# A change to a kernel

A Trainium2 kernel in Tile for eight cores. Each change is traced through the code before it is run; then its result is given, and at the end why.

## The inputs

From the reference program:

~~~python
kernel_name = 'mk_pixart_seq_d2_seqx_r4_7b0447'
~~~

The reference program's inputs, by name, type and shape, before any split over the cores:

~~~text
x: bfloat16 [8, 112, 256]
ctx_1024: bfloat16 [8, 375, 256]
cond_1024: bfloat16 [8, 256]
L0_xcond_Wq: bfloat16 [256, 256]
L0_xcond_bq: bfloat16 [256]
L0_xcond_Wkv: bfloat16 [256, 512]
L0_xcond_bkv: bfloat16 [512]
L0_xcond_Wp: bfloat16 [256, 256]
L0_xcond_bp: bfloat16 [256]
L0_xcond_Wss_q: bfloat16 [256, 512]
L0_xcond_bss_q: bfloat16 [512]
L0_xcond_Wss_kv: bfloat16 [256, 512]
L0_xcond_bss_kv: bfloat16 [512]
L1_xcond_ada_w: bfloat16 [256, 1536]
L1_xcond_ada_b: bfloat16 [1536]
L1_xcond_qkv_w: bfloat16 [256, 768]
L1_xcond_qkv_b: bfloat16 [768]
L1_xcond_self_o_w: bfloat16 [256, 256]
L1_xcond_self_o_b: bfloat16 [256]
L1_xcond_norm2_g: bfloat16 [256]
L1_xcond_norm2_b: bfloat16 [256]
L1_xcond_q_w: bfloat16 [256, 256]
L1_xcond_q_b: bfloat16 [256]
L1_xcond_kv_w: bfloat16 [256, 512]
L1_xcond_kv_b: bfloat16 [512]
L1_xcond_cross_o_w: bfloat16 [256, 256]
L1_xcond_cross_o_b: bfloat16 [256]
L1_xcond_mlp_w1: bfloat16 [256, 1024]
L1_xcond_mlp_b1: bfloat16 [1024]
L1_xcond_mlp_w2: bfloat16 [1024, 256]
L1_xcond_mlp_b2: bfloat16 [256]
~~~

## The kernel

This version passes the check below.

~~~python
from concourse import mybir, bass
ACT = mybir.ActivationFunctionType
ALU = mybir.AluOpType
ET = mybir.EngineType
F32 = mybir.dt.float32
F32R = mybir.dt.float32r
BF = mybir.dt.bfloat16
I32 = mybir.dt.int32
T = 112
C = 256
KP = [128, 128, 119]
NH = 16
L_MIN = 1e-30
L_MAX = 1e35
FILL = {0: 4400, 16: 224, 18: 48, 28: 992}
D = 16
def input_shard_spec():
    b = ("core_a", "core_b", "hbm")
    return {"x": (b, None, None), "ctx_1024": (b, None, None), "cond_1024": (b, None)}
def kernel(tc, ins, outs):
    nc = tc.nc
    out = outs[0]
    V, A, G, PE, SP = nc.vector, nc.scalar, nc.gpsimd, nc.tensor, nc.sync
    engines = {ET.PE, ET.Activation, ET.DVE, ET.Pool, ET.SP}
    with tc.sbuf_pool(name="c", bufs=1) as c, tc.psum_pool(name="ps", bufs=1) as pp:
        res = c.tile([128, C], BF, name="res")
        with tc.manual_schedule(engines=engines):
            flag, exact = body(tc, ins, c, pp, res)
            bad = nc.values_load(flag[0:1, 0:1], min_val=0, max_val=1)
            with tc.If(bad > 0, preferred_fallthrough_block=False):
                exact()
        every = c.tile([128, 8, C], BF, name="every")
        H = C // 2
        with tc.collective(replica_groups=[list(range(8))], shared_outs=[every[:]], sems=2) as cc:
            n = [cc.remote_dma_broadcast_einops(every[0:T, :, h * H:(h + 1) * H], res[0:T, h * H:(h + 1) * H],
                                                remote_sem=cc.sems[h], repeat="R p f -> S p R f") for h in range(2)]
            for h in range(2):
                cc.wait_inc(cc.sems[h], n[h], acquire=[every[:]])
        nc.sync.dma_start(out=out[:, :, :].rearrange("b t c -> t b c"), in_=every[0:T])
def body(tc, ins, c, pp, res):
    nc = tc.nc
    V, A, G, SP = nc.vector, nc.scalar, nc.gpsimd, nc.sync
    def sb(name, shape, dt=BF):
        return c.tile(shape, dt, name=name)
    def sc(dt=F32):
        return pp.tile([128, 2, 512] if dt == F32 else [128, 2, 1024], dt, name="sc", tag="sc", bufs=2)
    def bank(tag, dt=F32):
        return pp.tile([128, 512] if dt == F32 else [128, 1024], dt, name=tag, tag=tag)
    def misc(dt=F32):
        return bank("misc", dt)
    def wt(key, name, lo=0, hi=None, kt=2):
        n = (hi or ins[key].shape[1]) - lo
        t = sb(name, [128, kt, n])
        return t, ins[key][:, lo:lo + n].rearrange("(k p) n -> p k n", p=128)
    def wload(eng, *a, **kw):
        t, src = wt(*a, **kw)
        eng.dma_start(out=t[:], in_=src)
        return t
    def wload_perm(eng, key, name):
        t = sb(name, [128, 2, C])
        w = ins[key][:, :].rearrange("(hf g r) n -> hf r g n", hf=2, g=2)
        for hf in range(2):
            eng.dma_start(out=t[hf * 64:(hf + 1) * 64, :, :], in_=w[hf])
        return t
    wz = sb("wz", [128, 256])
    V.memset(wz[:].bitcast(F32), 0.0)
    spare = [None, False]
    seq = [0]
    def use_spare(bank_, fresh=0):
        spare[0], spare[1] = bank_, fresh
    def keep_clock():
        n = FILL.get(seq[0], 0)
        seq[0] += 1
        while n > 0 and spare[0] is not None:
            k = min(n, 256)
            nc.tensor.matmul(spare[0][:, 256:256 + k], lhsT=wz[:, 0:128], rhs=wz[:, 0:k], start=spare[1] > 0, stop=True, skip_group_check=True)
            spare[1] = 0
            n -= k
        if spare[1] == 1:
            spare[1] = 0
    class Filled:
        def matmul(self, *a, **kw):
            keep_clock()
            return nc.tensor.matmul(*a, **kw)
        def transpose(self, *a, **kw):
            keep_clock()
            return nc.tensor.transpose(*a, **kw)
    PE = Filled()
    ctx = sb("ctx", [128, 3, C])
    x = sb("x", [128, C])
    condc = sb("condc", [128, 2])
    Bc0 = sb("Bc0", [128, 128])
    Bc1 = sb("Bc1", [128, 128])
    B0 = sb("B0", [128, 2 * C])
    B = sb("B", [128, 4096])
    V.memset(ctx[96:128, 2, :], 0.0)
    V.memset(Bc0[:], 0.0)
    V.memset(B0[:].bitcast(F32), 0.0)
    V.memset(Bc1[:], 0.0)
    Bc2 = sb("Bc2", [128, 128])
    V.memset(Bc2[:], 0.0)
    SP.dma_start(out=ctx[:, 0:2, :], in_=ins["ctx_1024"][0, 0:256, :].rearrange("(t p) c -> p t c", p=128))
    with nc.allow_non_contiguous_dma(reason="column load of cond"):
        A.dma_start(out=condc[:], in_=ins["cond_1024"][0, :].rearrange("(n p) -> p n", p=128))
    A.preload_act_table_set("natural_log_exp_and_others")
    A.dma_start(out=x[0:T, :], in_=ins["x"][0, :, :])
    A.dma_start(out=ctx[0:119, 2, :], in_=ins["ctx_1024"][0, 256:375, :])
    wss_kvs = wload(SP, "L0_xcond_Wss_kv", "wss_kvs", 0, 256)
    wss_q = wload(SP, "L0_xcond_Wss_q", "wss_q")
    wk0 = wload(SP, "L0_xcond_Wkv", "wk0", 0, 256)
    wq0 = wload(SP, "L0_xcond_Wq", "wq0")
    wss_kvb = wload(SP, "L0_xcond_Wss_kv", "wss_kvb", 256, 512)
    wv0 = wload(SP, "L0_xcond_Wkv", "wv0", 256, 512)
    for r, key, lo, hi in ((0, "L1_xcond_ada_b", 0, 1536), (12, "L0_xcond_bkv", 256, 512), (14, "L1_xcond_qkv_b", 512, 768),
                           (16, "L1_xcond_kv_b", 256, 512)):
        SP.dma_start(out=Bc2[r:r + (hi - lo) // 128, :], in_=ins[key][lo:hi].rearrange("(n p) -> n p", p=128))
    ada = wload(SP, "L1_xcond_ada_w", "ada")
    wp0 = wload_perm(SP, "L0_xcond_Wp", "wp0")
    qkv1 = wload(SP, "L1_xcond_qkv_w", "qkv1")
    so1 = wload_perm(SP, "L1_xcond_self_o_w", "so1")
    kv2 = wload(SP, "L1_xcond_kv_w", "kv2")
    q2 = wload(SP, "L1_xcond_q_w", "q2")
    co2 = wload_perm(SP, "L1_xcond_cross_o_w", "co2")
    w1 = wload(SP, "L1_xcond_mlp_w1", "w1")
    w2 = wload(SP, "L1_xcond_mlp_w2", "w2", kt=8)
    def chunks(dst, r, key, lo, hi):
        n = (hi - lo) // 128
        G.dma_start(out=dst[r:r + n, :], in_=ins[key][lo:hi].rearrange("(n p) -> n p", p=128))
    def row(dst, o, key, lo, hi):
        G.dma_start(out=dst[0:1, o:o + hi - lo], in_=ins[key][lo:hi].rearrange("(o n) -> o n", o=1))
    chunks(Bc0, 4, "L0_xcond_bss_kv", 0, 512)
    chunks(Bc0, 0, "L0_xcond_bss_q", 0, 512)
    ident = sb("ident", [128, 128])
    G.memset(ident[:], 0.0)
    G.affine_select(out=ident[:], in_=ident[:], compare_op=ALU.not_equal, fill=1.0, base=0,
                    pattern=[[-1, 128]], channel_multiplier=1)
    pi = sb("pi", [128, 1], I32)
    G.iota(pi[:], pattern=[[0, 1]], base=0, channel_multiplier=1)
    row(B0, 0, "L0_xcond_bq", 0, 256)
    mask = sb("mask", [128, 2], F32)
    mask2 = sb("mask2", [128, 2, T], F32)
    odd = sb("odd", [128, 1], I32)
    oddf = sb("oddf", [128, 1], F32)
    row(B0, 256, "L0_xcond_bp", 0, 256)
    r_qkv1, r_ada, r_o1, r_q2, r_v2, r_o2, r_m2, r_b1 = 0, 768, 1792, 2048, 2304, 2560, 2816, 3072
    r_g1, r_g2 = r_ada, r_ada + 768
    e0 = sb("e0", [128, 128])
    V.memset(e0[:], 0.0)
    V.memset(e0[0:1, :], 1.0)
    eps5 = sb("eps5", [128, 1], F32)
    eps6 = sb("eps6", [128, 1], F32)
    V.memset(eps5[:], 1e-5)
    V.memset(eps6[:], 1e-6)
    one0 = sb("one0", [128, 4], F32)
    V.memset(one0[:, 0:2], 1.0)
    V.memset(one0[:, 2:4], 0.0)
    hT = sb("hT", [128, 2, 128])
    OT = sb("OT", [128, 2, 128])
    h1 = sb("h1", [128, 8, 128])
    ones = sb("ones", [128, 1])
    V.memset(ones[:], 1.0)
    V.memset(hT[:, :, T:128], 0.0)
    V.memset(OT[:, :, T:128], 0.0)
    V.memset(h1[:, :, T:128], 0.0)
    Pt = [sb(f"P{i}", [128, 912]) for i in range(6)]
    for p in Pt:
        V.memset(p[:, 896:912], 0.0)
    KT0 = sb("KT0", [128, 2, 384])
    KT1 = sb("KT1", [128, 2, 128])
    KT2 = sb("KT2", [128, 2, 384])
    V.memset(KT1[:, :, T:128], 0.0)
    sel = sb("sel", [128, 2, 192])
    V.memset(sel[:], 0.0)
    Vt = [sb("V0", [128, 3, NH, 17]), sb("V1", [128, 1, NH, 17]), sb("V2", [128, 3, NH, 17])]
    for v in Vt:
        V.memset(v[:, :, :, 16:17], 1.0)
    def hd(a):
        return a.rearrange("p (h d) -> p h d", d=D)
    def ln_small(mvt, eps, n, name):
        lv = sb(name + "l", [128, 1], F32)
        r = sb(name + "r", [128, 1], F32)
        A.activation(lv[0:n, :], mvt, ACT.Ln, bias=eps[0:n, :])
        A.activation(r[0:n, :], lv[0:n, :], ACT.Exp, scale=-0.5)
        return r
    st = sb("st", [128, 4, 6], F32)
    mv = sb("mv", [128, 4, 2], F32)
    cn = sb("cn", [128, 3, C])
    ec = sb("ec", [128, 2], F32)
    silu = sb("silu", [128, 2])
    xn = sb("xn", [128, C])
    m_kv = sb("m_kv", [128, 4], F32)
    m_q = sb("m_q", [128, 4], F32)
    wk0s = sb("wk0s", [128, 2, C])
    wv0s = sb("wv0s", [128, 2, C])
    cnT = sb("cnT", [128, 2, 3, 128])
    ctT = sb("ctT", [128, 2, 3, 128])
    def ctx_tr(ps, src, t):
        for k in range(2):
            PE.transpose(ps[:, k * 128:(k + 1) * 128], src[:, t, k * 128:(k + 1) * 128], ident[:])
    def v2(ps):
        return ps[:, 0:256].rearrange("p (k n) -> p k n", k=2)
    def modcols(o, w, cols, Bc, r0, ncol):
        for j in range(ncol):
            for k in range(2):
                PE.matmul(o[:, j:j + 1], lhsT=w[:, k, cols + j * 128:cols + (j + 1) * 128], rhs=silu[:, k:k + 1],
                          start=(j == 0 and k == 0), stop=False, skip_group_check=True)
        PE.matmul(o, lhsT=Bc[:], rhs=ident[:, r0:r0 + ncol], start=False, stop=True, skip_group_check=True)
    def cnorm(t):
        V.tensor_scalar(cn[:, t, :], ctx[:, t, :], mv[:, t, 0:1], rs[t][:], op0=ALU.subtract, op1=ALU.mult)
    rs = [None] * 3
    A.activation(ec[:], condc[:], ACT.Exp, scale=-1.0)
    V.bn_stats(st[:, 0, :], ctx[:, 0, :])
    V.tensor_scalar(ec[:], ec[:], 1.0, None, op0=ALU.add)
    V.bn_stats(st[0:T, 3, :], x[0:T, :])
    V.bn_aggr(mv[:, 0, :], st[:, 0, :])
    V.tensor_scalar(odd[:], pi[:], 4, 1, op0=ALU.logical_shift_right, op1=ALU.bitwise_and)
    G.tensor_copy(oddf[:], odd[:])
    G.tensor_scalar(mask[:, 0:1], oddf[:], -0.25, 0.25, op0=ALU.mult, op1=ALU.add)
    G.tensor_scalar(mask[:, 1:2], oddf[:], 0.25, None, op0=ALU.mult)
    for e in range(2):
        G.tensor_copy(mask2[:, e, :], mask[:, e:e + 1].to_broadcast([128, T]))
    for gp in range(2):
        G.tensor_copy(sel[:, gp, 64:128], ident[:, gp * 64:(gp + 1) * 64])
    G.memset(B[:].bitcast(F32), 0.0)
    row(B, r_qkv1, "L1_xcond_qkv_b", 0, 768)
    row(B, r_ada, "L1_xcond_ada_b", 512, 1536)
    row(B, r_o1, "L1_xcond_self_o_b", 0, 256)
    chunks(Bc1, 12, "L1_xcond_norm2_g", 0, 256)
    chunks(Bc1, 14, "L1_xcond_norm2_b", 0, 256)
    row(B, r_q2, "L1_xcond_q_b", 0, 256)
    row(B, r_o2, "L1_xcond_cross_o_b", 0, 256)
    row(B, r_m2, "L1_xcond_mlp_b2", 0, 256)
    row(B, r_b1, "L1_xcond_mlp_b1", 0, 1024)
    V.reciprocal(ec[:], ec[:])
    V.bn_aggr(mv[0:T, 3, :], st[0:T, 3, :])
    V.tensor_tensor(silu[:], ec[:], condc[:], op=ALU.mult)
    rs[0] = ln_small(mv[:, 0, 1:2], eps5, 128, "c0")
    rx = ln_small(mv[0:T, 3, 1:2], eps5, T, "cx")
    mods = misc()
    use_spare(mods, 1)
    mods2 = bank("X")
    modcols(mods[:, 0:2], wss_kvs, 0, Bc0, 4, 2)
    modcols(mods2[:, 0:4], wss_q, 0, Bc0, 0, 4)
    V.bn_stats(st[:, 1, :], ctx[:, 1, :])
    cnorm(0)
    V.tensor_scalar(m_kv[:, 0:2], mods[:, 0:2], 1.0, None, op0=ALU.add)
    V.tensor_scalar(wk0s[:, 0, :], wk0[:, 0, :], m_kv[:, 0:1], None, op0=ALU.mult)
    A.activation(wk0s[:, 1, :], wk0[:, 1, :], ACT.Copy, scale=m_kv[:, 1:2])
    V.tensor_scalar(xn[0:T, :], x[0:T, :], mv[0:T, 3, 0:1], rx[0:T, :], op0=ALU.subtract, op1=ALU.mult)
    use_spare(bank("av1"), 2)
    tr0 = bank("av0", BF)
    ctx_tr(tr0, cn, 0)
    V.tensor_tensor(m_q[:], mods2[:, 0:4], one0[:], op=ALU.add)
    V.bn_aggr(mv[:, 1, :], st[:, 1, :])
    px = [bank("av1", BF), sc(BF)]
    spare[0] = None
    for k in range(2):
        PE.transpose(px[k][:, 0:T] if k == 0 else px[k][:, 0, 0:T], xn[0:T, k * 128:(k + 1) * 128], ident[0:T, 0:T])
    A.activation(cnT[:, :, 0, :], v2(tr0), ACT.Copy)
    V.tensor_scalar(hT[:, 0, 0:T], px[0][:, 0:T], m_q[:, 0:1], m_q[:, 2:3], op0=ALU.mult, op1=ALU.add)
    A.activation(hT[:, 1, 0:T], px[1][:, 0, 0:T], ACT.Identity, scale=m_q[:, 1:2], bias=m_q[:, 3:4])
    rs[1] = ln_small(mv[:, 1, 1:2], eps5, 128, "c1")
    def kmm(ps, w, c0, src, t):
        for hf in range(2):
            for k in range(2):
                PE.matmul(ps[:, hf * 128:(hf + 1) * 128], lhsT=w[:, k, c0 + hf * 128:c0 + (hf + 1) * 128], rhs=src[:, k, t, :],
                          start=(k == 0), stop=(k == 1))
    qbds = [sb(f"qbd{i}", [128, 2, 2, T]) for i in range(3)]
    qbd = qbds[0]
    def q_pre(q, brow, o, w=None, sh=None):
        for hf in range(2):
            PE.matmul(q[hf], lhsT=brow[:, o + hf * 128:o + (hf + 1) * 128], rhs=e0[:, 0:T], start=True, stop=False,
                      skip_group_check=True)
            if w is not None:
                for k in range(2):
                    PE.matmul(q[hf], lhsT=w[:, k, hf * 128:(hf + 1) * 128], rhs=sh[:, k, 0:T],
                              start=False, stop=False, skip_group_check=True)
    def q_main(q, w):
        for hf in range(2):
            for k in range(2):
                PE.matmul(q[hf], lhsT=w[:, k, hf * 128:(hf + 1) * 128], rhs=hT[:, k, 0:T],
                          start=False, stop=(k == 1), skip_group_check=True)
    def q_evac0(q):
        V.tensor_tensor(qbd[:, 0, :, :], q[0].unsqueeze(1).to_broadcast([128, 2, T]), mask2[:], op=ALU.mult)
    def q_evac1(q, eng=None):
        if eng is None:
            for e in range(2):
                A.activation(qbd[:, 1, e, :], q[1], ACT.Copy, scale=mask[:, e:e + 1])
        else:
            V.tensor_tensor(qbd[:, 1, :, :], q[1].unsqueeze(1).to_broadcast([128, 2, T]), mask2[:], op=ALU.mult)
    qfull = [None]
    def qtiles():
        qfull[0] = misc()
        return [qfull[0][:, 0:T], sc()[:, 0, 0:T]]
    kps = bank("av0")
    kmm(kps, wk0s, 0, cnT, 0)
    V.tensor_copy(KT0[:, :, 0:128], v2(kps))
    q = qtiles()
    q_pre(q, B0, 0)
    use_spare(bank("X"), 2)
    q_main(q, wq0)
    tr2 = bank("av1", BF)
    q_evac0(q)
    q_evac1(q)
    cnorm(1)
    V.bn_stats(st[:, 2, :], ctx[:, 2, :])
    V.bn_aggr(mv[:, 2, :], st[:, 2, :])
    rs[2] = ln_small(mv[:, 2, 1:2], eps5, 128, "c2")
    X = None
    xstate = [True]
    def xadd(pairs):
        for l, r in pairs:
            PE.matmul(X[:, 0:C], lhsT=l, rhs=r, start=xstate[0], stop=True, skip_group_check=True)
            xstate[0] = False
    def bcast(src, name):
        t = sb(name, [128, 2, 128])
        V.tensor_copy(t[:], src.unsqueeze(2).to_broadcast([128, 2, 128]))
        return t
    O = sb("O", [128, C])
    recs = sb("recs", [128, 3, 2, 8], F32)
    lim = sb("lim", [128, 2, 48])
    flag = sb("flag", [128, 1], I32)
    cm = sb("cm", [128, 2])
    kneg = sb("kneg", [128, 2], F32)
    inv_n = sb("inv_n", [128, 1])
    V.memset(inv_n[:], 1.0 / sum(KP))
    def scores(s, KTt, kt, gp):
        for hf in range(2):
            for gi in range(2):
                g = gp * 2 + gi
                PE.matmul(s[:, gi, hf * 224:(hf + 1) * 224], lhsT=KTt[32 * g:32 * g + 32, hf, kt * 128:(kt + 1) * 128],
                          rhs=qbd[32 * g:32 * g + 32, hf, :, :].rearrange("p e t -> p (e t)"),
                          start=True, stop=True, tile_position=(32 * g, 0))
    def finish_attention(a, avs, wo, bcol, fill):
        rec = recs[:, a]
        def norm(gp):
            a3 = avs[gp][0:T, 0:136].rearrange("p (h d) -> p h d", d=17)
            V.reciprocal(rec[0:T, gp, :], a3[:, :, 16])
            V.tensor_tensor(hd(O[0:T, gp * 128:(gp + 1) * 128]), a3[:, :, 0:D],
                            rec[0:T, gp, :].unsqueeze(2).to_broadcast([T, 8, D]), op=ALU.mult)
        def tro(gp, tag):
            ps = bank(tag, BF)
            PE.transpose(ps[:, 0:T], O[0:T, gp * 128:(gp + 1) * 128], ident[0:T, 0:T])
            return ps
        norm(0)
        t0 = tro(0, "misc")
        A.activation(OT[:, 0, 0:T], t0[:, 0:T], ACT.Identity, bias=bcol[:, 0:1])
        norm(1)
        fill("t0")
        t1 = tro(1, "av0")
        V.tensor_scalar(OT[:, 1, 0:T], t1[:, 0:T], bcol[:, 1:2], None, op0=ALU.add)
        xadd([(OT[:, 0, :], wo[:, 0, :])])
        fill("t1")
        xadd([(OT[:, 1, :], wo[:, 1, :])])
        fill("end")
    def attention(a, KTt, Vtile, kps, wo, bcol, fills, lag=0):
        steps = [(kt, gp) for kt in range(len(kps)) for gp in range(2)]
        n = len(steps)
        s = {}
        avs = [None, None]
        nxt = [0]
        def sco(i):
            s[i] = sc()
            scores(s[i], KTt, *steps[i])
        def avm(i):
            kt, gp = steps[i]
            kp = kps[kt]
            if avs[gp] is None:
                avs[gp] = bank(f"av{gp}")
                if a == 0:
                    use_spare(avs[gp], 1)
            for j in range(8):
                gi, hf, e = j // 4, (j // 2) % 2, j % 2
                h = hf * 8 + (gp * 2 + gi) * 2 + e
                m = hf * 4 + gi * 2 + e
                PE.matmul(avs[gp][:, m * 17:(m + 1) * 17], lhsT=Pt[i][0:kp, j * T:j * T + 128], rhs=Vtile[0:kp, kt, h, :],
                          start=(kt == 0 and j == 0), stop=(kt == len(kps) - 1), skip_group_check=True)
        def fill(k):
            for f in fills.get(k, ()):
                f()
        sco(0)
        fill("s0")
        sco(1)
        fill("s1")
        for i, (kt, gp) in enumerate(steps):
            kp = kps[kt]
            A.activation(Pt[i][0:kp, 0:896].rearrange("p (g n) -> p g n", g=2), s[i][0:kp, :, 0:448], ACT.Exp)
            if i + 2 < n:
                sco(i + 2)
            fill(i)
            top = i if i == n - 1 or not lag else i - 1 if i == n - 2 else i - lag
            while nxt[0] <= top:
                avm(nxt[0])
                nxt[0] += 1
        fill("av")
        finish_attention(a, avs, wo, bcol, fill)
    def layer_norm(li, mid=None, act=True):
        st = sb(f"lst{li}", [128, 6], F32)
        mv = sb(f"lmv{li}", [128, 2], F32)
        V.bn_stats(st[0:T, :], X[0:T, 0:C])
        V.bn_aggr(mv[0:T, :], st[0:T, :])
        r = ln_small(mv[0:T, 1:2], eps6, T, f"ln{li}")
        xc = sb(f"xc{li}", [128, C], F32R)
        V.tensor_scalar(xc[0:T, :], X[0:T, 0:C], mv[0:T, 0:1], None, op0=ALU.subtract)
        dg = sb(f"dg{li}", [128, T], F32R)
        V.tensor_scalar(dg[0:T, :], identf[0:T, 0:T], r[0:T, :], None, op0=ALU.mult)
        if mid:
            mid(r)
        use_spare(X)
        p0, p1 = bank("av0"), bank("av1")
        for k, p in ((0, p0), (1, p1)):
            PE.matmul(p[:, 0:T], lhsT=xc[0:T, k * 128:(k + 1) * 128], rhs=dg[0:T, :], start=True, stop=True)
        V.tensor_copy(hT[:, 0, 0:T], p0[:, 0:T])
        if act:
            A.activation(hT[:, 1, 0:T], p1[:, 0:T], ACT.Copy)
        else:
            V.tensor_copy(hT[:, 1, 0:T], p1[:, 0:T])
    def vmm(o, w, c0, src, t):
        for k in range(2):
            PE.matmul(o, lhsT=src[:, k, t, :], rhs=w[:, k, c0:c0 + C], start=(k == 0), stop=(k == 1))
    identf = sb("identf", [128, 128], F32)
    shc0 = sb("shc0", [128, 2])
    bcols = sb("bcols", [128, 6], F32)
    bn = sb("bn", [128, 6])
    bps = {}
    def bias_part1():
        ps = bps[0] = misc()
        PE.matmul(ps[:, 0:6], lhsT=Bc2[:], rhs=ident[:, 12:18], start=True, stop=False, skip_group_check=True)
        for i, (w, c0, sh) in enumerate(((wv0, 0, shc0), (qkv1, 512, shc1))):
            for hf in range(2):
                for k in range(2):
                    PE.matmul(ps[:, i * 2 + hf:i * 2 + hf + 1], lhsT=w[:, k, c0 + hf * 128:c0 + (hf + 1) * 128], rhs=sh[:, k:k + 1],
                              start=False, stop=(k == 1), skip_group_check=True)
        V.tensor_copy(bn[:], ps[:, 0:6])
    def bias_part2():
        ps = bps[0]
        bv = bn[:].rearrange("p (i h) -> p h i", h=2)
        for gp in range(2):
            for hf in range(2):
                PE.matmul(ps[:, 16 + gp * 3:19 + gp * 3], lhsT=sel[:, gp, 64 - hf * 64:192 - hf * 64], rhs=bv[:, hf, :],
                          start=(gp == 0 and hf == 0), stop=(hf == 1), skip_group_check=True)
        V.tensor_copy(bcols[:], ps[:, 16:22])
    def l0_t1():
        tr1 = bank("X", BF)
        use_spare(misc(), 2)
        ctx_tr(tr1, cn, 1)
        V.tensor_copy(cnT[:, :, 1, :], v2(tr1))
        cnorm(2)
    def l0_k1():
        kps1 = bank("X")
        kmm(kps1, wk0s, 0, cnT, 1)
        V.tensor_copy(KT0[:, :, 128:256], v2(kps1))
    def l0_k2():
        ctx_tr(tr2, cn, 2)
        V.tensor_copy(cnT[:, :, 2, :], v2(tr2))
    def l0_k2b():
        use_spare(bank("av1"), 2)
        kps2 = bank("av0")
        kmm(kps2, wk0s, 0, cnT, 2)
        V.tensor_copy(KT0[:, :, 256:384], v2(kps2))
    def l0_mods():
        ps = misc()
        modcols(ps[:, 0:2], wss_kvb, 0, Bc0, 6, 2)
        V.tensor_copy(shc0[:], ps[:, 0:2])
    def l0_wv():
        for k in range(2):
            V.tensor_scalar(wv0s[:, k, :], wv0[:, k, :], m_kv[:, k:k + 1], None, op0=ALU.mult)
    def l0_v(t, tag):
        ps = bank(tag)
        vmm(ps[:, 0:C], wv0s, 0, cnT, t)
        V.tensor_copy(Vt[0][:, t, :, 0:D], hd(ps[:, 0:C]))
    def l0_x():
        nonlocal X
        X = bank("X")
        use_spare(X, 1)
        xadd([(ident[0:T, :], x[0:T, :]), (e0[:], B0[:, 256:512])])
    m_msa = sb("m_msa", [128, 4], F32)
    qkv1s = sb("qkv1s", [128, 2, 768])
    sh1 = sb("sh1", [128, 2, 128])
    cmod = sb("cmod", [128, 16], F32)
    shc1 = sb("shc1", [128, 2])
    def msa():
        ps = misc()
        modcols(ps[:, 0:4], ada, 0, Bc2, 0, 4)
        V.tensor_copy(m_msa[:, 0:2], ps[:, 0:2])
        V.tensor_scalar(m_msa[:, 2:4], ps[:, 2:4], 1.0, None, op0=ALU.add)
        V.tensor_copy(shc1[:], ps[:, 0:2])
        V.tensor_copy(sh1[:], m_msa[:, 0:2].unsqueeze(2).to_broadcast([128, 2, 128]))
    def msa_w():
        for k in range(2):
            V.tensor_scalar(qkv1s[:, k, :], qkv1[:, k, :], m_msa[:, 2 + k:3 + k], None, op0=ALU.mult)
    q2s = sb("q2s", [128, 2, C])
    sh2 = sb("sh2", [128, 2, 128])
    def cross_consts():
        ps = sc()[:, 0, :]
        PE.matmul(ps[:, 4:8], lhsT=Bc1[:], rhs=ident[:, 12:16], start=True, stop=True, skip_group_check=True)
        for k in range(2):
            for t in range(3):
                PE.matmul(ps[:, 8 + k:9 + k], lhsT=ctx[:, t, k * 128:(k + 1) * 128], rhs=inv_n[:], start=False, stop=(t == 2),
                          skip_group_check=True)
        V.tensor_copy(cmod[:, 0:4], ps[:, 4:8])
        V.tensor_copy(cm[:], ps[:, 8:10])
    def key_mean():
        ps = sc()[:, 0, :]
        for hf in range(2):
            for k in range(2):
                PE.matmul(ps[:, hf:hf + 1], lhsT=kv2[:, k, hf * 128:(hf + 1) * 128], rhs=cm[:, k:k + 1],
                          start=(hf == 0 and k == 0), stop=(k == 1), skip_group_check=True)
        V.tensor_scalar(kneg[:], ps[:, 0:2], -1.0, None, op0=ALU.mult)
    def cross_cast():
        V.tensor_copy(sh2[:], cmod[:, 2:4].unsqueeze(2).to_broadcast([128, 2, 128]))
        for k in range(2):
            G.tensor_scalar(q2s[:, k, :], q2[:, k, :], cmod[:, k:k + 1], None, op0=ALU.mult)
    siluB = sb("siluB", [128, 2, 128])
    gate1 = sb("gate1", [128, C])
    gate2 = sb("gate2", [128, C])
    so1g = sb("so1g", [128, 2, C])
    def gate(ps, c0, r):
        PE.matmul(ps, lhsT=e0[:], rhs=B[:, r:r + C], start=True, stop=False)
        for k in range(2):
            PE.matmul(ps, lhsT=siluB[:, k, :], rhs=ada[:, k, c0:c0 + C], start=False, stop=(k == 1))
    def consts():
        V.tensor_copy(identf[:], ident[:])
        V.tensor_copy(siluB[:], silu[:].unsqueeze(2).to_broadcast([128, 2, 128]))
    def ct_tr():
        ps = sc(BF)
        for k in range(2):
            for t in range(3):
                PE.transpose(ps[:, k, t * 128:(t + 1) * 128], ctx[:, t, k * 128:(k + 1) * 128], ident[:])
        return ps
    def ct_evac(ps):
        A.activation(ctT[:].rearrange("p k t n -> p k (t n)"), ps[:, :, 0:384], ACT.Copy)
    def gate1_mm():
        ps = bank("av0")
        gate(ps[:, 0:C], 512, r_g1)
        return ps
    def gate1_evac(ps):
        A.activation(gate1[:], ps[:, 0:C], ACT.Copy)
        for k in range(2):
            G.tensor_tensor(so1g[:, k, :], so1[:, k, :], gate1[:], op=ALU.mult)
        G.tensor_tensor(B[0:1, r_o1:r_o1 + C], B[0:1, r_o1:r_o1 + C], gate1[0:1, :], op=ALU.mult)
    attention(0, KT0, Vt[0], KP, wp0, bcols[:, 0::3], {
        "s0": [l0_t1],
        "s1": [l0_k1, l0_k2, l0_mods, l0_wv],
        0: [l0_k2b, msa],
        1: [lambda: l0_v(0, "X")],
        2: [bias_part1, lambda: l0_v(1, "X")],
        3: [bias_part2, lambda: l0_v(2, "misc"), consts, msa_w],
        "av": [l0_x],
        "t0": [cross_consts],
        "t1": [key_mean],
        "end": [cross_cast],
    }, lag=3)
    qbd = qbds[1]
    q = qtiles()
    use_spare(qfull[0], 1)
    q_pre(q, B, r_qkv1, qkv1, sh1)
    g1p = gate1_mm()
    ctp = ct_tr()
    layer_norm(1, mid=lambda r: gate1_evac(g1p))
    ct_evac(ctp)
    q_main(q, qkv1s)
    def k1():
        for hf in range(2):
            ps = bank(f"av{hf}")
            for k in range(2):
                PE.matmul(ps[:, 0:T], lhsT=qkv1s[:, k, 256 + hf * 128:256 + (hf + 1) * 128], rhs=hT[:, k, 0:T],
                          start=(k == 0), stop=(k == 1))
            A.activation(KT1[:, hf, 0:T], ps[:, 0:T], ACT.Copy)
    k1()
    q_evac0(q)
    q_evac1(q, V)
    def v1():
        ps = misc()
        for k in range(2):
            PE.matmul(ps[:, 0:C], lhsT=hT[:, k, :], rhs=qkv1s[:, k, 512:768], start=(k == 0), stop=(k == 1))
        V.tensor_copy(Vt[1][:, 0, :, 0:D], hd(ps[:, 0:C]))
    k2ps = {}
    def k2_mm():
        ps = sc()
        for hf in range(2):
            for k in range(2):
                PE.matmul(ps[:, hf, 0:384], lhsT=kv2[:, k, hf * 128:(hf + 1) * 128],
                          rhs=ctT[:, k, :, :].rearrange("p t n -> p (t n)"), start=(k == 0), stop=(k == 1))
        return ps
    def k2_evac(ps):
        for hf in range(2):
            A.activation(KT2[:, hf, :], ps[:, hf, 0:384], ACT.Identity, bias=kneg[:, hf:hf + 1])
    m_mlp = sb("m_mlp", [128, 4], F32)
    sh3 = sb("sh3", [128, 2, 128])
    w1s = sb("w1s", [128, 2, 1024])
    w2g = sb("w2g", [128, 8, C])
    gps = {}
    def mlp_gate():
        ps = bank("av0")
        gate(ps[:, 0:C], 1280, r_g2)
        modcols(ps[:, 256:260], ada, 768, Bc2, 6, 4)
        gps[0] = ps
    def mlp_gate_evac():
        ps = gps[0]
        V.tensor_copy(m_mlp[:, 0:2], ps[:, 256:258])
        V.tensor_scalar(m_mlp[:, 2:4], ps[:, 258:260], 1.0, None, op0=ALU.add)
        V.tensor_copy(gate2[:], ps[:, 0:C])
    def mlp_prep1():
        V.tensor_copy(sh3[:], m_mlp[:, 0:2].unsqueeze(2).to_broadcast([128, 2, 128]))
        for k in range(2):
            V.tensor_scalar(w1s[:, k, :], w1[:, k, :], m_mlp[:, 2 + k:3 + k], None, op0=ALU.mult)
    def mlp_prep2():
        for k in range(8):
            (G if k > 3 else V).tensor_tensor(w2g[:, k, :], w2[:, k, :], gate2[:], op=ALU.mult)
        G.tensor_tensor(B[0:1, r_m2:r_m2 + C], B[0:1, r_m2:r_m2 + C], gate2[0:1, :], op=ALU.mult)
    def o1_bias():
        xadd([(e0[:], B[:, r_o1:r_o1 + C])])
    attention(1, KT1, Vt[1], [T], so1g, bcols[:, 1::3], {
        "s1": [v1],
        "av": [o1_bias],
    })
    qbd = qbds[2]
    def v2_mm(t, tag):
        ps = bank(tag)
        vmm(ps[:, 0:C], kv2, 256, ctT, t)
        V.tensor_copy(Vt[2][:, t, :, 0:D], hd(ps[:, 0:C]))
    q = qtiles()
    use_spare(qfull[0], 1)
    q_pre(q, B, r_q2, q2, sh2)
    k2p = k2_mm()
    layer_norm(2, mid=lambda r: k2_evac(k2p), act=False)
    xadd([(e0[:], B[:, r_o2:r_o2 + C])])
    q_main(q, q2s)
    q_evac0(q)
    q_evac1(q, V)
    hp = []
    def hs(j):
        return hp[j // 4][:, 0, (j % 4) * T:(j % 4 + 1) * T]
    def mlp_pre(lo, hi):
        if not hp:
            hp.extend([sc(), sc()])
        if hi == 8:
            use_spare(hp[1][:, 1, :])
        for j in range(lo, hi):
            PE.matmul(hs(j), lhsT=B[:, r_b1 + j * 128:r_b1 + (j + 1) * 128], rhs=e0[:, 0:T],
                      start=(j % 4 == 0), stop=False, skip_group_check=True)
            for k in range(2):
                PE.matmul(hs(j), lhsT=w1[:, k, j * 128:(j + 1) * 128], rhs=sh3[:, k, 0:T],
                          start=False, stop=False, skip_group_check=True)
    attention(2, KT2, Vt[2], KP, co2, bcols[:, 2::3], {
        "s1": [lambda: v2_mm(0, "misc"), lambda: v2_mm(1, "av1"), mlp_gate],
        0: [mlp_gate_evac, lambda: v2_mm(2, "misc")],
        1: [mlp_prep1],
        2: [mlp_prep2],
        "av": [lambda: mlp_pre(0, 1)],
        "t0": [lambda: mlp_pre(1, 2)],
        "end": [lambda: mlp_pre(2, 8)],
    }, lag=2)
    xh = sb("xh", [128, C // 2], F32)
    dummy = sb("dummy", [128, 1], F32)
    layer_norm(3, mid=lambda r: A.activation(dummy[0:T, :], r[0:T, :], ACT.Gelu_apprx_tanh), act=False)
    def mlp(mid=None):
        use_spare(hp[1][:, 1, :])
        for j in range(8):
            for k in range(2):
                PE.matmul(hs(j), lhsT=w1s[:, k, j * 128:(j + 1) * 128], rhs=hT[:, k, 0:T], start=False, stop=(k == 1), skip_group_check=True)
        if mid:
            mid[0]()
        H = C // 2
        A.activation(xh[0:T, :], X[0:T, H:C], ACT.Copy)
        Y = misc()
        for b in range(2):
            A.activation(h1[:, b * 4:(b + 1) * 4, 0:T], hp[b][:, 0, 0:448].rearrange("p (j t) -> p j t", j=4), ACT.Gelu_apprx_tanh)
            if b == 0:
                for ps, o in ((X, 0), (Y, H)):
                    PE.matmul(ps[:, 0:H], lhsT=e0[:], rhs=B[:, r_m2 + o:r_m2 + o + H], start=(o > 0), stop=True, skip_group_check=True)
            for ps, o in ((X, 0), (Y, H)):
                for j in range(b * 4, b * 4 + 4):
                    PE.matmul(ps[:, 0:H], lhsT=h1[:, j, :], rhs=w2g[:, j, o:o + H], start=False, stop=True, skip_group_check=True)
                if mid and b == 0 and o == 0:
                    mid[1]()
                if b == 1 and o == 0:
                    A.activation(res[0:T, 0:H], X[0:T, 0:H], ACT.Copy)
        V.tensor_tensor(res[0:T, H:C], Y[0:T, 0:H], xh[0:T, :], op=ALU.add)
    def guard1():
        r = recs[0:T].rearrange("p a g h -> p (a g h)")
        G.tensor_scalar(lim[0:T, 0, :], r, 1.0 / L_MAX, None, op0=ALU.is_ge)
        G.tensor_scalar(lim[0:T, 1, :], r, 1.0 / L_MIN, None, op0=ALU.is_le)
        G.tensor_tensor(lim[0:T, 0, :], lim[0:T, 0, :], lim[0:T, 1, :], op=ALU.mult)
        ps = bank("av1")
        PE.matmul(ps[0:48, 0:1], lhsT=lim[0:T, 0, :], rhs=ones[0:T, :], start=True, stop=True)
        V.tensor_scalar(lim[0:48, 1, 0:1], ps[0:48, 0:1], T - 0.5, None, op0=ALU.is_ge)
    def guard2():
        ps = bank("av0")
        PE.matmul(ps[0:1, 0:1], lhsT=lim[0:48, 1, 0:1], rhs=ones[0:48, :], start=True, stop=True)
        V.tensor_scalar(flag[0:1, :], ps[0:1, 0:1], 47.5, None, op0=ALU.is_lt)
    mlp((guard1, guard2))
    def exact():
        nonlocal X, qbd
        def attend(a, KTt, Vtile, kps, wo, bcol):
            nk = sum(kps)
            avs = [bank("av0"), bank("av1")]
            for gp in range(2):
                for j in range(8):
                    gi, hf, e = j // 4, (j // 2) % 2, j % 2
                    g = gp * 2 + gi
                    h = hf * 8 + g * 2 + e
                    m = hf * 4 + gi * 2 + e
                    ps = misc()
                    PE.matmul(ps[0:T, 0:nk], lhsT=qbds[a][32 * g:32 * g + 32, hf, e, :], rhs=KTt[32 * g:32 * g + 32, hf, 0:nk],
                              start=True, stop=True, tile_position=(32 * g, 0))
                    V.reduce_max(mx[0:T, :], ps[0:T, 0:nk], axis=mybir.AxisListType.X)
                    V.tensor_scalar(mx[0:T, :], mx[0:T, :], -1.0, None, op0=ALU.mult)
                    A.activation(Pe[0:T, 0:nk], ps[0:T, 0:nk], ACT.Exp, bias=mx[0:T, :])
                    pt = sc(BF)
                    for kt, kp in enumerate(kps):
                        PE.transpose(pt[0:kp, 0, kt * 128:kt * 128 + T], Pe[0:T, kt * 128:kt * 128 + kp], ident[0:T, 0:T])
                        V.tensor_copy(PeT[0:kp, kt, :], pt[0:kp, 0, kt * 128:kt * 128 + T])
                    for kt, kp in enumerate(kps):
                        PE.matmul(avs[gp][0:T, m * 17:(m + 1) * 17], lhsT=PeT[0:kp, kt, :], rhs=Vtile[0:kp, kt, h, :],
                                  start=(j == 0 and kt == 0), stop=(kt == len(kps) - 1), skip_group_check=True)
            finish_attention(a, avs, wo, bcol, lambda k: None)
        seq[0] = 1 << 20
        mx = sb("mx", [128, 1], F32)
        Pe = sb("Pe", [128, 384])
        PeT = sb("PeT", [128, 3, T])
        xstate[0] = True
        l0_x()
        attend(0, KT0, Vt[0], KP, wp0, bcols[:, 0::3])
        qbd = qbds[1]
        q = qtiles()
        q_pre(q, B, r_qkv1, qkv1, sh1)
        layer_norm("1e")
        q_main(q, qkv1s)
        k1()
        q_evac0(q)
        q_evac1(q, V)
        v1()
        o1_bias()
        attend(1, KT1, Vt[1], [T], so1g, bcols[:, 1::3])
        qbd = qbds[2]
        q = qtiles()
        q_pre(q, B, r_q2, q2, sh2)
        layer_norm("2e")
        xadd([(e0[:], B[:, r_o2:r_o2 + C])])
        q_main(q, q2s)
        q_evac0(q)
        q_evac1(q, V)
        attend(2, KT2, Vt[2], KP, co2, bcols[:, 2::3])
        hp.clear()
        mlp_pre(0, 8)
        layer_norm("3e")
        mlp()
    return flag, exact
~~~

## The check

Each version is built for the chip and then run in the instruction-level simulator with its race detector on. The run must end, and the outputs must be finite and agree with the reference within bounds. A version can fail by a data race, a semaphore race, a deadlock, NaN or inf, wrong values, a read of memory that it has not written, or a refusal by the build. The simulator fills memory that was never written with NaN and refuses most reads of bytes that still belong to an earlier tile. Tile gives a tile its slot at its first write; tiles of one tag take their slots in the order in which the code first writes them, while other ready work may be reordered; a deadlock over slots is found when the kernel is built. The race detector takes semaphore waits and drains, with what follows from them, as order. Queue order serves between TensorE's matmuls and transposes, except in the row-tile case below; on another engine it does not order a compute instruction's write after an earlier compute instruction's read, whatever the distance. It also counts as data races, when nothing orders them, two engines on one PSUM bank and 32-partition quadrant, reads included; two matmuls from different row tiles of one tiling mode into one bank and quadrant; and two Pool instructions in which different Q7 cores both read or both write the same 16 partitions, the cores being counted from each operand's start partition. A wait on an engine's compute instruction covers its earlier compute instructions. Most reads of SBUF or PSUM bytes last written under another tensor's name are refused, padding included.

## Change 1, to the kernel above

~~~diff
--- before.py
+++ after.py
@@ -12,7 +12,7 @@
 NH = 16
 L_MIN = 1e-30
 L_MAX = 1e35
-FILL = {0: 4400, 16: 224, 18: 48, 28: 992}
+FILL = {0: 4400, 16: 224, 18: 48, 28: 992, 235: 480, 353: 240, 355: 300}
 D = 16
 def input_shard_spec():
     b = ("core_a", "core_b", "hbm")
~~~

### Trace

1. The diff has one hunk: `FILL` gains keys 235: 480, 353: 240 and 355: 300. These keys are values of `seq[0]`, the count of calls through `PE`. Each key adds filler matmuls (`wz` by `wz`, K = 128, M = 128) into columns 256 and up of whatever bank `spare[0]` names at that call. No pool, tag, semaphore or shape is declared anew.

2. Which calls are these? Before attention 0: `modcols` 5 and 9 (0–13), `ctx_tr` 14–15, px 16–17, `kmm` 18–21, `q_pre` 22–23, `q_main` 24–27. Scores begin at 28, which matches the existing key 28.
Attention 0: scores 28–31, `l0_t1` 32–33, scores 34–37, s1 38–48, scores 49–52, `l0_k2b` and `msa` 53–65, scores 66–69, `l0_v` 70–71, scores 72–75, bias and V 76–86, scores 87–90, 91–96, six `avm` 97–144. Then `l0_x` 145–146 and the finish 147–161.

3. Next: `q_pre` 162–167, `gate1_mm` 168–170, `ct_tr` 171–176, layer norm 177–178, `q_main` 179–182, `k1` 183–186. Attention 1 runs 187–217: scores 8, `v1` 2, `avm` 16, bias 1, finish 4. Then `q_pre` 218–223, `k2_mm` 224–227, layer norm 228–229, `xadd` 230, `q_main` 231–234. Call 235 is the first score matmul of attention 2, with spare X from `use_spare(X)`.

4. Attention 2: scores 235–242, two `v2_mm` 243–246, `mlp_gate` 247–258, scores 259–262, `v2_mm` 263–264, scores 265–272, `avm(0)` 273–280, scores 281–284, the other `avm` 285–324. `mlp_pre` and the finish take 325–334, and `mlp_pre(2, 8)` takes 335–352. Layer norm 3 takes 353 and 354, spare X. Call 355 is the first matmul in `mlp`, after `use_spare(hp[1][:, 1, :])`.

5. Fill 235: 256 then 224 columns, X[:, 256:512] and X[:, 256:480], `start` False because `spare[1]` is 0. Does it add onto an old tile? The first `xadd` in `l0_x` has `start=True` and M = 128. The Trainium skill's PSUM page says this clears the written bits of the whole 2 KiB bank over the written quadrants. Bits at 256 and up are clear, so the first filler overwrites with zero and the second adds to X's own zeros. X[:, 0:256] is untouched.

6. Could it collide with VectorE reading X? `bn_stats` and the subtraction of layer norm 2 precede `xadd` 230, which already writes X, and Tile orders same-bank pairs of two engines. Closed.

7. Fill 353: X[:, 256:496], `start` False, onto zeros from 235. VectorE's reads of X come before it in code and the same bank tracking orders them; the following matmul needs `xc` in any case. The later `A.activation(xh...)` reads X after these writes. Closed.

8. Fill 355: `hp[1][:, 1, 256:512]`, then 256:300. `use_spare(hp[1][:, 1, :])` leaves `fresh=0`, so `start=spare[1] > 0` is False. Who has written that half under `hp[1]`'s name? `hs(j)` is `hp[j // 4][:, 0, ...]`, so only half 0 is written, and its `start=True` matmul clears half 0's bank alone. Half 1 is a different bank with no first matmul.

9. What do that bank's bits hold? `hp` takes the two `sc` slots last used by score tiles s[4] and s[5]. `scores` writes `s[:, gi, hf * 224:(hf + 1) * 224]` with `start=True`. For gi = 1 the hf = 0 write covers 0:224; the hf = 1 write clears the bank and sets 224:448, in all four quadrants since M = 128. So columns 256–447 have the bit set and hold old scores.

10. The filler adds zero there, which requires reading the partial sum under the new name. Those bytes were last written by an earlier score tile. Columns 448–511 are clear and would be overwritten. Would it hurt values? The Gelu reads `hp[b][:, 0, 0:448]` only, so no output depends on half 1; the old scores are finite. The harm is the stale accumulate itself, which the check refuses as a read of another tensor's bytes.

11. Does an order fault come first? The slot handover, from the Exp on s[4] or s[5] to `hp[1]`'s first write, precedes 355. No engine reads half 1. The exact path sets `seq[0] = 1 << 20`, so no fill runs there.

12. Fills 235 and 353 are sound. Fill 355 accumulates on every schedule onto 192 columns of an earlier tile. The forecast is a refused stale read; the residual doubt is whether the accumulate counts as a read, as the values are unaffected.

Verdict before the run: it reads memory that it has not written, or goes out of bounds (chance of passing: 30 in 100).

### Result

The version read memory that it had not written, or went out of bounds.

~~~text
concourse.bass_interp.WorkerFailure: Worker process crashed during simulation: 1 (exit code 1), 2 (exit code 1), 3 (exit code 1), 4 (exit code 1), 5 (exit code 1), 6 (exit code 1), 7 (exit code 1), 8 (exit code 1)
Worker 1 raised RuntimeError: Attempt to read data for psum tensor sc_849 (id: 66) accessed memory that's potentially conflicting with
- sc_800 (line 46, id: 63)
~~~

## Trying a fix

Steps 8 to 10 found this fault. `sc_849` is likely `hp[1]`, and `sc_800`, on line 46, the score tile whose `sc` slot it took over. Key 355 sets it off. The first filler must start half 1's bank afresh, so `mlp` has to pass `fresh=1`.

~~~diff
--- before.py
+++ after.py
@@ -657,5 +657,5 @@
     layer_norm(3, mid=lambda r: A.activation(dummy[0:T, :], r[0:T, :], ACT.Gelu_apprx_tanh), act=False)
     def mlp(mid=None):
-        use_spare(hp[1][:, 1, :])
+        use_spare(hp[1][:, 1, :], 1)
         for j in range(8):
             for k in range(2):
~~~

Call 355 is the first after `use_spare` in `mlp`, so `fresh` survives to it. Its 256-column filler starts the bank and overwrites; the 44-column one adds to those zeros. The cleared bank holds only half 1, so the sums in half 0 keep their bits. Fills 235 and 353 land on columns of `X` whose bits are clear, then on zeros. The remaining risk is a second fault hidden behind the crash. Chance of passing: 92 in 100.

The patched version passed the check.

The run confirms that a first filler with `start=True` cures the refusal while all three new keys stay; no overlap is given up. The patched version was not run on a chip. Fills 235 and 353 passed only together with it. `mlp_pre` still calls `use_spare(hp[1][:, 1, :])` with `fresh=0`: no key lies in 335 to 352, but one there would meet the same bank, so that line is another place to mend.

## Why change 1 failed

The rule that decides is the one on the Trainium skill's PSUM page: a matmul without `first_mm` adds where the written bit is set, and the simulator treats that add as a read of the bytes. Before the change no key fired after either `use_spare(hp[1][:, 1, :])`, so the half was never touched.

Only the checker objects: `wz` is zero, and `Gelu_apprx_tanh` reads just `hp[b][:, 0, 0:448]`, so no output on a chip uses the bank. A chip was not run.

The trace in hindsight. Steps 8 to 10 decided it, and they hold. A recount gives call 235 as the first score of attention 2, 353 as the first matmul of layer norm 3, 355 as the first in `mlp`, and 192 stale columns.

Step 9 names `s[4]` and `s[5]` for the pair of `hp` tiles; `hp[1]` itself follows `s[5]`. The doubt in step 12, whether an accumulate counts as a read, is settled by the message. The fills at 235 and 353 are kept in the patched version, which passed, as step 12 expected of them.

To carry over. When a filler or other matmul with `start=False` is aimed at a reused PSUM slot, check for each bank and quadrant separately that every column it writes either has its written bit clear or was last written under the tile's present name, even if the added values are zero and never read. A start matmul under the present name in the same bank that covers the same quadrants clears those bits; columns whose bits an earlier tile left clear are overwritten, and need nothing.
